# A change to a kernel

A Trainium2 kernel in raw Bass. Each change is traced through the code before it is run; then its result is given, and at the end why.

## The inputs

From the reference program:

~~~python
kernel_name = 'mk_seq_postln_d2_jaxref_r8_0b02cb'
~~~

The reference program's inputs, by name, type and shape:

~~~text
L0_attn_x: float32 [32, 256, 128]
L0_attn_W_in: float32 [256, 128]
L0_attn_conv_w: float32 [128, 4]
L0_attn_conv_b: float32 [128]
L0_attn_W_dt: float32 [128, 128]
L0_attn_b_dt: float32 [128]
L0_attn_A_log: float32 [128, 16]
L0_attn_Bp: float32 [128, 16]
L0_attn_Cp: float32 [128, 16]
L0_attn_Dp: float32 [128]
L0_attn_W_out: float32 [128, 128]
L0_ffn_w1_w: float32 [512, 128]
L0_ffn_w1_s: float32 [512]
L0_ffn_w2_w: float32 [512, 128]
L0_ffn_w2_s: float32 [512]
L0_ffn_h1_w: float32 [512, 512]
L0_ffn_h1_s: float32 [512]
L0_ffn_h2_w: float32 [512, 512]
L0_ffn_h2_s: float32 [512]
L0_ffn_w3_w: float32 [128, 512]
L0_ffn_w3_s: float32 [128]
L1_attn_Wq: float32 [128, 1024]
L1_attn_Wk: float32 [128, 1024]
L1_attn_Wv: float32 [128, 1024]
L1_attn_W_pre_th: float32 [16, 16]
L1_attn_W_post_th: float32 [16, 16]
L1_attn_mem_k: float32 [16, 4, 64]
L1_attn_mem_v: float32 [16, 4, 64]
L1_attn_head_scale_params: float32 [1, 16, 1, 1]
L1_attn_Wg: float32 [128, 1024]
L1_attn_bg: float32 [1024]
L1_attn_Wo: float32 [1024, 128]
L1_ffn_w1_w: float32 [512, 128]
L1_ffn_w1_s: float32 [512]
L1_ffn_w2_w: float32 [512, 128]
L1_ffn_w2_s: float32 [512]
L1_ffn_h1_w: float32 [512, 512]
L1_ffn_h1_s: float32 [512]
L1_ffn_h2_w: float32 [512, 512]
L1_ffn_h2_s: float32 [512]
L1_ffn_w3_w: float32 [128, 512]
L1_ffn_w3_s: float32 [128]
~~~

## The kernel

This version passes the check below. Parts that the changes do not touch are left out, as marked.

~~~python
from contextlib import ExitStack
import numpy as np
import concourse.bass as bass
from concourse import mybir
F32 = mybir.dt.float32
ALU = mybir.AluOpType
ACT = mybir.ActivationFunctionType
AXIS = mybir.AxisListType
P = 128
SEQS, SEQ = 32, 256
STATES, TAPS = 16, 4
HID = 512
HC = HID // P
HEADS, DH, MEM, TOPK = 16, 64, 4, 64
INNER = HEADS * DH
IC = INNER // P
KEYS = MEM + SEQ
QG = P // HEADS
GROUPS = SEQ // QG
QUADS = GROUPS // 4
# ... lines 21 to 27 stand in the diff
def seen_by(group):
    return MEM + QG * (group + 1)
class Room:
    def __init__(self, nc, ctx):
        self.nc, self.ctx = nc, ctx
    def sem(self, name):
        return self.ctx.enter_context(self.nc.semaphore(name))
    def sems(self, name, n):
        return [self.sem(f"{name}{i}") for i in range(n)]
    def sb(self, name, shape):
        return self.ctx.enter_context(self.nc.sbuf_tensor(name, shape, F32))
    def sbs(self, name, shape, n):
        return [self.sb(f"{name}{i}", shape) for i in range(n)]
class Root:
    STEPS = 4
# ... lines 43 to 45 left out
        self.stepped = sems.sem(name + "_stepped")
    def act_guess(self, act, k, v, y, t):
        act.activation(t, v, ACT.Ln).then_inc(self.logged, 1)
        act.wait_ge(self.logged, k + 1)
        act.activation(y, t, ACT.Exp, scale=-0.5).then_inc(self.guessed, 1)
    def pool_step(self, pool, k, v, y, t):
        pool.wait_ge(self.guessed, k + 1)
        pool.tensor_tensor(t, y, y, ALU.mult).then_inc(self.stepped, 1)
        pool.wait_ge(self.stepped, 4 * k + 1)
        pool.tensor_tensor(t, t, v, ALU.mult).then_inc(self.stepped, 1)
        pool.wait_ge(self.stepped, 4 * k + 2)
        pool.tensor_scalar(t, t, -0.5, 1.5, ALU.mult, ALU.add).then_inc(self.stepped, 1)
        pool.wait_ge(self.stepped, 4 * k + 3)
        pool.tensor_tensor(y, y, t, ALU.mult).then_inc(self.stepped, 1)
class Norm:
    def __init__(self, room, sems, name, meanmat, ident, after=None):
        self.cen, self.sq = room.sb(name + "_cen", [P, SEQ]), room.sb(name + "_sq", [P, SEQ])
        self.var, self.rs, self.t = (room.sb(f"{name}_{n}", [P, 2]) for n in ("var", "rs", "t"))
        self.meanmat, self.ident = meanmat, ident
        self.base = 0
# ... lines 66 to 116 left out
    def __init__(self, room, sems, name, banks, after=None):
        self.name = name
        self.banks = banks
        self.base = 0
# ... lines 121 to 175 left out
    def pe_hidden(self, pe, layer, m, src, made, ready=None):
# ... lines 177 to 184 left out
    def pe_h1(self, pe, k, m):
        k += self.base
        self.pe_hidden(pe, "h1", m, self.a, self.h1_made, (self.gated, 2 * k) if m == 0 else None)
    def act_h1(self, act, k, half):
        k += self.base
        act.wait_ge(self.h1_made, 2 * k + half + 1)
        o = self.banks["h1"][half]
        for m in range(2):
            mm = 2 * half + m
            last = act.activation(self.b[:, mm, :], o[:, m * SEQ:(m + 1) * SEQ], ACT.Gelu, scale=self.scale(2, mm))
        last.then_inc(self.h1_kept, 1)
    def pe_h2(self, pe, k, m):
        k += self.base
        self.pe_hidden(pe, "h2", m, self.b, self.h2_made, (self.h1_kept, 2 * k) if m == 0 else None)
    def act_h2(self, act, k, half):
        k += self.base
        act.wait_ge(self.h2_made, 2 * k + half + 1)
        o = self.banks["h2"][half]
        for m in range(2):
            mm = 2 * half + m
            last = act.activation(self.a[:, mm, :], o[:, m * SEQ:(m + 1) * SEQ], ACT.Gelu, scale=self.scale(3, mm))
        last.then_inc(self.h2_kept, 1)
# ... lines 207 to 219 left out
class Shared:
    def __init__(self, nc, ctx, d):
        room = self.room = Room(nc, ctx)
        self.d = d
        self.bank = [ctx.enter_context(nc.psum_tensor(f"bank{i}", [P, 512], F32)) for i in range(8)]
        self.x_mid = nc.dram_tensor("x_mid", [P, SEQS * SEQ], F32).ap()
        self.weights0_in, self.weights1_in = room.sem("weights0_in"), room.sem("weights1_in")
        self.ident, self.meanmat = room.sb("w_ident", [P, P]), room.sb("w_meanmat", [P, P])
# ... lines 228 to 236 left out
        self.f1 = Ffn(room, room, "f1", {k: bank[6:8] for k in ("w1", "w2", "h1", "h2", "w3")}, self.f0)
# ... lines 238 to 247 left out
def mixer_phase(nc, sh, ctx):
    d, bank, ident = sh.d, sh.bank, sh.ident
    sems, room = sh.room, Room(nc, ctx)
# ... lines 251 to 285 left out
    PERIODS = SEQS + 4
    def seq(b):
        return 0 <= b < SEQS
# ... lines 289 to 549 left out
def attention_phase(nc, sh, ctx, out):
    d, bank, ident = sh.d, sh.bank, sh.ident
    sems, room = sh.room, Room(nc, ctx)
    f1 = sh.f1
    f1.hidden(room)
    SLOT, PERIODS, KM = 8, SEQS + 2, HEADS * MEM
    BEATS = QUADS * SLOT
# ... lines 557 to 559 left out
    ROW = [sum(width(k) for k in range(g)) for g in range(GROUPS + 1)]
    ROW[GROUPS - 2:GROUPS] = ROW[GROUPS - 2] + KEYS, ROW[GROUPS - 2]
    T8 = room.sbs("T8_", [P, ROW[GROUPS]], 2)
    def pair_scores(b, g):
        at = min(ROW[g], ROW[g + 1])
        return T8[b % 2][:, at:at + min(2 * width(g), 512)]
    def scores(b, g, a=0, z=None):
        z = seen_by(g) if z is None else z
        return T8[b % 2][:, ROW[g] + a:ROW[g] + z]
    QUAD = [(30 - 2 * i, 31 - 2 * i, 2 * i, 2 * i + 1) for i in range(QUADS)]
# ... lines 570 to 582 stand in the diff
    v_tails = nc.dram_tensor("v_tails", [P, INNER], F32).ap()
    N1 = SEQ - (HALF - 1) * QG
    AT0, AT1 = room.sb("AT0", [P, HEADS, SEQ]), room.sb("AT1", [P, HEADS, N1])
# ... lines 586 to 593 stand in the diff
    peak, total, share = (room.sbs(n, [P, 4], 2) for n in ("peak", "total", "share"))
    r2, r3, x_c = room.sb("r2", [P, SEQ]), room.sb("r3", [P, SEQ]), room.sb("x_c", [P, SEQ])
    x_d = room.sbs("x_d", [P, SEQ], 2)
    hh = room.sb("hh", [P, 2 * IC])
    mkv = room.sb("mkv", [KM, 4])
    nc_ = Norm(room, sems, "nc", sh.meanmat, ident, sh.na)
    nd = Norm(room, sems, "nd", sh.meanmat, ident, sh.nb)
# ... lines 601 to 603 left out
    regrouped = [sems.sems(f"regrouped{blk}_", 4) for blk in range(2)]
    zeroed, pre_ready, mk_stage, memk_ready, wo_ready = (sems.sem(n) for n in
                                                         ("zeroed", "pre_ready", "mk_stage", "memk_ready", "wo_ready"))
    mk_root, q_root, k_root = Root(sems, "mk"), Root(sems, "q"), Root(sems, "k")
# ... lines 608 to 632 stand in the diff
        for b in range(2):
            sp.wait_ge(sh.mid_out[b], 16 * (SEQS // 2))
# ... lines 635 to 641 left out
        def regroup(b, blk):
            sp.wait_ge(s_kept, S_ALL * b + S_BEFORE[blk] + len(S_PIECES[blk]))
# ... lines 644 to 674 left out
    def tensor(pe):
# ... lines 676 to 688 left out
        def q_piece(b, c2):
            x = xb[b % NXB]
            o = FRONT[c2 % 2]
            if c2 >= 2:
                pe.wait_ge(q_kept, IC // 2 * b + c2 - 1)
            for c in range(2):
                at = (2 * c2 + c) * P
                last = pe.matmul(o[:, c * SEQ:(c + 1) * SEQ], sh.wq[:, at:at + P], x[:, MEM:], start=True, stop=True)
            last.then_inc(q_made, 1)
        def q_sum(b, c2):
# ... lines 699 to 706 left out
        def q_turn(b):
            pe.wait_ge(qn_made, b + 1)
            for t in range(2):
                last = pe.transpose(Q_TURN[:, t * HEADS:(t + 1) * HEADS], qn[:, t * P:(t + 1) * P], ident[0:HEADS, 0:HEADS])
            last.then_inc(q_turned, 1)
        def k_piece(b, t, f):
            x = xb[b % NXB]
            if t == 0 and f == 0:
                pe.wait_ge(x_loaded[b % NXB], 16 * (b // NXB + 1))
# ... lines 716 to 722 stand in the diff
            pe.wait_ge(k_scaled, 4 * b + 2 * t + c4 + 1)
            if t or c4:
# ... lines 725 to 747 stand in the diff
            if k % 2 == 0:
                pe.wait_ge(regrouped[blk][k // 2], 64 * (b + 1))
            if n:
                pe.wait_ge(t_kept, n)
            pe.matmul(MIX[:, 0:pair.shape[-1]], pre[:], pair, start=True, stop=True).then_inc(premixed, 1)
        def mix_back(b, i, j):
# ... lines 754 to 761 left out
            if g >= HALF:
                m = min(width(g), 2 * P) - P
                last = pe.matmul(at1[0:m, j * P:(j + 1) * P], scores(b, g, P, P + m), posts[j][:], start=True, stop=True)
            if g in (HALF - 1, GROUPS - 1):
                c = P if g == HALF - 1 else 2 * P
# ... lines 767 to 773 stand in the diff
                pe.wait_ge(v_kept, len(WV) * (b + 1))
# ... lines 775 to 787 stand in the diff
                if c in (0, IC - 2):
                    pe.wait_ge(ctx_gated, IC // 2 * b + (3 if c == 0 else 4))
                last = pe.matmul(BACK[0][:, 0:SEQ], sh.wo[:, c, :], gate[:, c, :], start=c == 0, stop=c == IC - 1)
# ... lines 791 to 797 left out
        def g_piece(b, c2):
            o = FRONT[c2 % 2]
            if c2 < 2 and seq(b + 1):
                pe.wait_ge(q_kept, IC // 2 * (b + 1) + c2 + 3)
            if c2 >= 2:
                pe.wait_ge(g_kept, IC // 2 * b + c2 - 1)
            for c in range(2):
                at = (2 * c2 + c) * P
                last = pe.matmul(o[:, c * SEQ:(c + 1) * SEQ], sh.wg[:, at:at + P], xb[b % NXB][:, MEM:], start=True, stop=True)
            last.then_inc(g_made, 1)
# ... lines 808 to 877 stand in the diff
                    for k in range(PAIRS):
                        if PREMIX_BEAT[blk][k] == t and seq(f):
                            premix(f, blk, k)
    def scalar(act):
# ... lines 882 to 885 left out
        act.activation(sq[0][0:KM, 0:DH], sh.mk[:, 0:DH], ACT.Square).then_inc(mk_stage, 1)
        act.wait_ge(mk_stage, 3)
        mk_root.act_guess(act, 0, mkv[:, 1:2], mkv[:, 3:4], mkv[:, 2:3])
        act.wait_ge(tail_stage, 1)
        act.activation(V_tail[:, 0:512], bank[1][:], ACT.Copy)
# ... lines 891 to 912 stand in the diff
                           K_TURN[:].rearrange("p (c t) -> p c t", c=4), ACT.Copy).then_inc(k_kept, 1)
# ... lines 914 to 927 stand in the diff
        def q_guess(b):
            act.wait_ge(q_clipped, b + 1)
            q_root.act_guess(act, b, q_sq[:], rq[:], q_t[:])
        def s_keep(b, blk, piece):
            n = S_BEFORE[blk] + piece
            act.wait_ge(s_made, S_ALL * b + n + 1)
            if n == 0:
                act.wait_ge(q_root.stepped, Root.STEPS * (b + 1))
# ... lines 936 to 945 left out
        def t_keep(b, blk, k):
            pair = pair_scores(b, PREMIX[blk][2 * k])
            act.wait_ge(premixed, 2 * PAIRS * b + PAIRS * blk + k + 1)
            act.activation(pair, MIX[:, 0:pair.shape[-1]], ACT.Copy).then_inc(t_kept, 1)
        def at_keep(b, i):
# ... lines 951 to 956 left out
            q0, two = big * QG, 2 * QG
# ... lines 958 to 964 left out
            if i == QUADS - 1:
                act.activation(AT1[0:MEM, :, 0:QG], turn(at1[0:MEM, 2 * P:3 * P]), ACT.Copy).then_inc(at_kept, 1)
        def v_keep(b, n):
            t, f = WV[n]
            act.wait_ge(v_made, len(WV) * b + n + 1)
            act.activation(V[:, t, f * 512:(f + 1) * 512], BACK[n % 2][:], ACT.Copy).then_inc(v_kept, 1)
        def g_keep(b, c2):
            act.wait_ge(g_made, IC // 2 * b + c2 + 1)
            for c in range(2):
                cc = 2 * c2 + c
                last = act.activation(gate[:, cc, :], FRONT[c2 % 2][:, c * SEQ:(c + 1) * SEQ], ACT.Tanh,
                                      bias=hh[:, IC + cc:IC + cc + 1], scale=0.5)
            last.then_inc(g_kept, 1)
# ... lines 978 to 1054 stand in the diff
                            t_keep(f, blk, k)
    def vector(dve):
        for s in sh.mixed_end:
# ... lines 1058 to 1060 left out
        dve.tensor_reduce(mkv[:, 0:1], sq[0][0:KM, 0:DH], AXIS.X, ALU.add).then_inc(mk_stage, 1)
        dve.wait_ge(mk_stage, 2)
        dve.tensor_scalar(mkv[:, 1:2], mkv[:, 0:1], NORM_EPS ** 2, None, ALU.max).then_inc(mk_stage, 1)
        dve.wait_ge(mk_root.stepped, Root.STEPS)
        dve.tensor_scalar(sq[1][0:KM, 0:P], sh.mk[:], mkv[:, 3:4], None, ALU.mult).then_inc(mk_stage, 1)
        dve.wait_ge(mk_stage, 5)
        for half in range(2):
            rows = slice(half * DH, (half + 1) * DH)
            src = bank[0][rows, 0:KM].rearrange("p (c two m) -> p c two m", two=2, m=MEM)[:, :, half, :]
            dve.tensor_copy(kT[rows, :, 0:MEM], src).then_inc(memk_ready, 1)
        dve.tensor_scalar(hh[:], sh.hv[:], 0.5, None, ALU.mult).then_inc(mk_stage, 1)
        dve.wait_ge(mk_stage, 6)
        for c in range(IC):
            last = dve.tensor_scalar(sh.wo[:, c, :], sh.wo[:, c, :], hh[:, c:c + 1], None, ALU.mult)
        last.then_inc(wo_ready, 1)
        dve.wait_ge(mixes_in, 16 * 2 * QG)
# ... lines 1077 to 1083 stand in the diff
            dve.reciprocal(share[k % 2][:], total[k % 2][:]).then_inc(shared, 1)
        def cut(b, i, j, turned_at):
            nonlocal count
            k, g = QUADS * b + i, QUAD[i][j]
# ... lines 1088 to 1124 stand in the diff
            k = QUADS * b + i
            for j, g in enumerate(QUAD[i]):
                if j % 2 == 0:
                    dve.wait_ge(masked, HALF * b + PAIR_AT[g] + 1)
                dve.max(top[k % 2][:, j, :], scores(b, g)).then_inc(ranked, 1)
                firsts[j] = count = count + 1
# ... lines 1131 to 1138 stand in the diff
                pair = [cut(b, i, j, at[j]) for j in (j0, j0 + 1)]
                while pair:
                    left = []
                    for one in pair:
                        if next(one, "ended") != "ended":
# ... lines 1144 to 1168 stand in the diff
                dve.wait_ge(g_kept, IC // 2 * (b + 1))
            view = gate[:, 2 * c2:2 * c2 + 2, :].rearrange("p c t -> p (c t)")
            dve.scalar_tensor_tensor(out=view, in0=view, scalar=1.0, in1=BACK[c2 % 2][:], op0=ALU.add,
                                     op1=ALU.mult).then_inc(ctx_gated, 1)
        for p in range(PERIODS):
            f, r, a = p, p - 1, p - 2
            for t in range(BEATS):
                slot, u = divmod(t, SLOT)
                if seq(r):
                    if u == 0:
                        ranking, steps, done = rank(r, slot), rank_steps(slot), 0
                    while done < steps * (u + 1) // SLOT:
                        next(ranking)
# ... lines 1182 to 1223 stand in the diff
        for b in range(2):
# ... lines 1225 to 1231 stand in the diff
        last.then_inc(zeroed, 1)
        mk_root.pool_step(pool, 0, mkv[:, 1:2], mkv[:, 3:4], mkv[:, 2:3])
        pool.wait_ge(mixes_in, 16 * 2 * QG)
        def share_posts(k):
            pool.wait_ge(shared, k + 1)
            if k:
# ... lines 1238 to 1248 stand in the diff
            at = ROW[g] + seen_by(g) - QG
            apart = ROW[g + 1] + seen_by(g + 1) - QG - at
            for one in range(2):
                at1 = at + one * apart
                last = pool.tensor_tensor(T8[b % 2][:, at1:at1 + QG], T8[b % 2][:, at1:at1 + QG], sh.mask[:], ALU.add)
            last.then_inc(masked, 1)
# ... lines 1255 to 1278 stand in the diff
                        if PREMIX_BEAT[blk][k] == t and seq(f):
                            hide(f, blk, k)
# ... lines 1281 to 1342 left out
~~~

## The check

Each version is built for the chip and then run in the instruction-level simulator with its race detector on. The run must end, and the outputs must be finite and agree with the reference within bounds. A version can fail by a data race, a semaphore race, a deadlock, NaN or inf, wrong values, a read of memory that it has not written, or a refusal by the build. The simulator fills memory that was never written with NaN and refuses most reads of bytes that still belong to an earlier tile.

## Change 1, to the kernel above

~~~diff
--- before.py
+++ after.py
@@ -21,7 +21,8 @@
 QK_SCALE = 10.0
 LN_EPS = 1e-5
 NORM_EPS = 1e-12
-MASKED = float(np.finfo(np.float32).min)
+LOWEST = float(np.finfo(np.float32).min)
+MASKED, CUT = LOWEST / 2, LOWEST * 0.45
 HALF = GROUPS // 2
 W_LO, W_HI = MEM + P, KEYS
 EXP_LN, SILU, GELU = "natural_log_exp_and_others", "silu_and_others", "gelu_and_others"
@@ -570,13 +571,13 @@
     PREMIX = [list(range(HALF)), [g for i in range(QUADS) for g in (30 - 2 * i, 31 - 2 * i)]]
     PAIR_AT = {g: (blk * HALF + k) // 2 for blk in range(2) for k, g in enumerate(PREMIX[blk])}
     SN = room.sb("SN", [P, HEADS, KEYS])
-    qz = room.sb("qz", [P, HEADS, SEQ])
+    qT = room.sb("qT", [P, IC, SEQ])
     kT = room.sb("kT", [P, IC, KEYS])
-    ktok = room.sb("ktok", [P, INNER])
+    ktok = room.sbs("ktok", [P, INNER], 2)
     sq = room.sbs("sq", [P, 512], 2)
     qn = room.sb("qn", [HEADS, SEQ])
     q_sq, q_t, rq = (room.sb(n, [P, 2 * HEADS]) for n in ("q_sq", "q_t", "rq"))
-    k_sq, k_t, rk = (room.sb(n, [P, HEADS]) for n in ("k_sq", "k_t", "rk"))
+    k_sq, k_t, rk = (room.sbs(n, [P, HEADS], 2) for n in ("k_sq", "k_t", "rk"))
     V, V2 = room.sb("V", [P, 2, INNER]), room.sb("V2", [MEM, INNER])
     gate = room.sb("gate", [P, IC, SEQ])
     x_tail, V_tail = gate[:, 0, 0:SEQS * MEM], SN[:].rearrange("p h t -> p (h t)")[:, 0:INNER]
@@ -586,8 +587,8 @@
     AT2 = room.sb("AT2", [MEM, HEADS, QG])
     NXB = 3
     xb = room.sbs("xb", [P, MEM + SEQ], NXB)
-    E = room.sbs("E", [P, KEYS], 4)
-    W = room.sbs("W", [P, KEYS], 2)
+    off = room.sbs("off", [P, KEYS], 4)
+    W = room.sbs("W", [P, KEYS], 4)
     neg = room.sbs("neg", [P, P], 2)
     posts = room.sbs("posts", [P, P], 4)
     top = room.sbs("top", [P, 4, 8], 2)
@@ -608,25 +609,54 @@
     q_made, q_squared, q_kept, q_summed = (sems.sem(n) for n in ("q_made", "q_squared", "q_kept", "q_summed"))
     qn_made, q_turned, q_clipped = (sems.sem(n) for n in ("qn_made", "q_turned", "q_clipped"))
     k_made, k_squared, k_reduced, k_clipped = (sems.sem(n) for n in ("k_made", "k_squared", "k_reduced", "k_clipped"))
+    k_raw, k_folded = sems.sem("k_raw"), sems.sem("k_folded")
     k_scaled, k_turned, k_kept = (sems.sem(n) for n in ("k_scaled", "k_turned", "k_kept"))
     s_made, s_kept = sems.sem("s_made"), sems.sem("s_kept")
     premixed, t_kept, masked = sems.sem("premixed"), sems.sem("t_kept"), sems.sem("masked")
     ranked, peaked, turned, e_made, shared = (sems.sem(n) for n in ("ranked", "peaked", "turned", "e_made", "shared"))
+    limited, off_made, cut_made = sems.sems("limited", 4), sems.sem("off_made"), sems.sem("cut_made")
     posts_made, back_mixed, at_kept = sems.sem("posts_made"), sems.sem("back_mixed"), sems.sem("at_kept")
     v_made, v_kept, g_made, g_kept = (sems.sem(n) for n in ("v_made", "v_kept", "g_made", "g_kept"))
     attended, ctx_gated, wo_made, r2_made = (sems.sem(n) for n in ("attended", "ctx_gated", "wo_made", "r2_made"))
     KEPT = [sum(3 + (k in (0, QUADS - 1)) for k in range(i)) for i in range(QUADS + 1)]
     AT_KEEPS = KEPT[QUADS]
-    S_PIECES = [[range(h, min(h + 3, HEADS)) for h in range(0, HEADS, 3)], [range(h, h + 1) for h in range(HEADS)]]
+    S_PIECES = [[range(h + half, min(h + 6, HEADS), 2) for h in range(0, HEADS, 6) for half in range(2)],
+                [range(h, h + 1) for h in range(HEADS)]]
     S_BEFORE = (0, len(S_PIECES[0]))
     S_ALL = len(S_PIECES[0]) + len(S_PIECES[1])
-    PREMIX_BEAT = [list(range(35, 51, 2)), [51, 53, 54, 56, 57, 59, 60, 62]]
+    PREMIX_BEAT = [list(range(36, 52, 2)), [51, 53, 54, 56, 57, 59, 60, 62]]
     PAIRS = HALF // 2
     FRONT, MIX, ATB, BACK = bank[0:3], bank[3], bank[4:6], bank[6:8]
     K_TURN, Q_SUMS, Q_TURN = FRONT[2], FRONT[2], FRONT[2]
     WV = [(t, f) for t in range(2) for f in range(2)]
     TURNED = [g for g in range(GROUPS) if seen_by(g) > TOPK and seen_by(g) - TOPK + 1 < TOPK]
     WHOLE = [g for g in range(GROUPS) if seen_by(g) <= TOPK]
+    CUTS = [[i for i in range(QUADS) if QUAD[i][j] not in WHOLE] for j in range(4)]
+    def limit(g):
+        below = seen_by(g) - TOPK + 1
+        return (True, below) if below < TOPK else (False, TOPK)
+    def rank_steps(i, wide_only=False):
+        n = 5
+        for g in QUAD[i][:2] if wide_only else QUAD[i]:
+            if g not in WHOLE:
+                turn, nth = limit(g)
+                n += turn + 2 * ((nth - 1) // 8)
+        return n
+    def cuts_before(b, i, j):
+        order = [QUAD[x][y] for x in range(QUADS) for y in range(4) if QUAD[x][y] not in WHOLE]
+        return b * len(order) + order.index(QUAD[i][j])
+    WIDE_CUT = [-(-rank_steps(i, True) * SLOT // rank_steps(i)) for i in range(QUADS)]
+    WIDE_EXP = [u + 1 for u in WIDE_CUT]
+    NARROW_CUT, NARROW_EXP, SHARE, MIX_BACK, AT_KEEP = SLOT, SLOT + 2, SLOT + 4, SLOT + 5, SLOT + 9
+    LAST_MIX, LAST_KEEP = (5, 6), 7
+    ATTEND, GATE, WO, R2 = (8, 10, 11, 13), (9, 11, 12, 14), 15, 16
+    Q, Q_SUM, Q_KEPT, QT, Q_CLIP, Q_ROOT = (15, 16, 18, 20), (17, 18, 20, 21), 22, 23, 24, 27
+    MEAN1, CEN1, VAR1, LIFT1, SPREAD1, END1 = 17, 18, 19, 20, 22, 24
+    GATES, S_SET, X_SET = (22, 22, 24, 25), 22, 26
+    W1, W2, GATED, H1, H1_KEPT, H2, H2_KEPT = 24, 26, (27, 28), 29, (31, 33), 36, (38, 40)
+    W3, R3, MEAN2, CEN2, VAR2, LIFT2, SPREAD2, END2 = 42, 45, 46, 47, 48, 49, 51, 53
+    V_BEATS = (52, 54, 57, 60)
+    S0, S1 = (28, 30, 32), 41
     def seq(b):
         return 0 <= b < SEQS
     def sync(sp):
@@ -716,7 +746,7 @@
                 if b:
                     pe.wait_ge(s_kept, S_ALL * b)
             if t:
-                pe.wait_ge(k_scaled, 4 * b + f + 1)
+                pe.wait_ge(k_raw, 4 * b + f + 1)
             pe.matmul(FRONT[f][:], x[:, MEM + t * P:MEM + (t + 1) * P], sh.wk[:, f * 512:(f + 1) * 512],
                       start=True, stop=True).then_inc(k_made, 1)
         def k_turn(b, t, c4):
@@ -725,23 +755,25 @@
                 pe.wait_ge(k_kept, 4 * b + 2 * t + c4)
             for c in range(4):
                 at = (4 * c4 + c) * P
-                last = pe.transpose(K_TURN[:, c * P:(c + 1) * P], ktok[:, at:at + P], ident[:])
+                last = pe.transpose(K_TURN[:, c * P:(c + 1) * P], ktok[t][:, at:at + P], ident[:])
             last.then_inc(k_turned, 1)
         def score(b, blk, piece):
             n = S_BEFORE[blk] + piece
-            o = FRONT[n % 3]
             if n == 0:
                 pe.wait_ge(q_clipped, b + 1)
                 pe.wait_ge(q_kept, IC // 2 * (b + 1))
                 if b:
                     pe.wait_ge(g_kept, IC // 2 * b)
-            if n >= 3:
-                pe.wait_ge(s_kept, S_ALL * b + n - 2)
+            if n >= 2:
+                pe.wait_ge(s_kept, S_ALL * b + n - 1)
             w = W_LO if blk == 0 else W_HI
-            for j, h in enumerate(S_PIECES[blk][piece]):
-                last = pe.matmul(o[:, j * w:(j + 1) * w], qz[:, h, blk * P:(blk + 1) * P], kT[:, h // 2, 0:w],
-                                 start=True, stop=True)
-            last.then_inc(s_made, 1)
+            for j, even in enumerate(S_PIECES[blk][piece]):
+                for half in range(2):
+                    rows = slice(half * DH, (half + 1) * DH)
+                    last = pe.matmul(FRONT[(n + half) % 3][:, j * w:(j + 1) * w], qT[rows, even // 2, blk * P:(blk + 1) * P],
+                                     kT[rows, even // 2, 0:w], start=True, stop=True)
+                    if j == len(S_PIECES[blk][piece]) - 1:
+                        last.then_inc(s_made, 1)
         def premix(b, blk, k):
             pair = pair_scores(b, PREMIX[blk][2 * k])
             n = 2 * PAIRS * b + PAIRS * blk + k
@@ -767,7 +799,7 @@
                 last = pe.matmul(at1[0:MEM, 2 * P:3 * P], scores(b, g, c, c + MEM), posts[j][:], start=True, stop=True)
             last.then_inc(back_mixed, 1)
         def attend(b, c2):
-            o = BACK[c2 % 2]
+            o, cols = BACK[c2 % 2], lambda h: slice(h * DH, (h + 1) * DH)
             if c2 == 0:
                 pe.wait_ge(at_kept, AT_KEEPS * (b + 1))
                 pe.wait_ge(memv_in, 32 * (b + 1))
@@ -775,13 +807,13 @@
             if c2 >= 2:
                 pe.wait_ge(ctx_gated, IC // 2 * b + c2 - 1)
             for c in range(2):
-                for half in range(2):
-                    h = 2 * (2 * c2 + c) + half
-                    out_ = o[half * DH:(half + 1) * DH, c * SEQ:(c + 1) * SEQ]
-                    cols = slice(h * DH, (h + 1) * DH)
-                    pe.matmul(out_, V[:, 0, cols], AT0[:, h, :], start=True, stop=False)
-                    pe.matmul(out_[:, SEQ - N1:SEQ], V[:, 1, cols], AT1[:, h, :], start=False, stop=False)
-                    last = pe.matmul(out_[:, SEQ - QG:SEQ], V2[:, cols], AT2[:, h, :], start=False, stop=True)
+                tiles = [(o[half * DH:(half + 1) * DH, c * SEQ:(c + 1) * SEQ], 2 * (2 * c2 + c) + half) for half in range(2)]
+                for out_, h in tiles:
+                    pe.matmul(out_, V[:, 0, cols(h)], AT0[:, h, :], start=True, stop=False)
+                for out_, h in tiles:
+                    pe.matmul(out_[:, SEQ - N1:SEQ], V[:, 1, cols(h)], AT1[:, h, :], start=False, stop=False)
+                for out_, h in tiles:
+                    last = pe.matmul(out_[:, SEQ - QG:SEQ], V2[:, cols(h)], AT2[:, h, :], start=False, stop=True)
             last.then_inc(attended, 1)
         def project_out(b):
             for c in range(IC):
@@ -808,70 +840,68 @@
         for p in range(PERIODS):
             f, r, a = p, p - 1, p - 2
             for t in range(BEATS):
-                slot, u = divmod(t, SLOT)
                 if t in (0, 1) and seq(f):
                     k_piece(f, 0, t)
-                if t in (2, 3) and seq(a):
-                    mix_back(a, QUADS - 1, 2 * (t - 2))
-                    mix_back(a, QUADS - 1, 2 * (t - 2) + 1)
-                if 12 <= t < 16 and seq(r):
-                    mix_back(r, 0, t - 12)
-                if slot >= 2 and 2 <= u < 6 and seq(r):
-                    mix_back(r, slot - 1, u - 2)
+                if t in ATTEND and seq(a):
+                    attend(a, ATTEND.index(t))
+                if t in LAST_MIX and seq(a):
+                    mix_back(a, QUADS - 1, 2 * LAST_MIX.index(t))
+                    mix_back(a, QUADS - 1, 2 * LAST_MIX.index(t) + 1)
+                for i in range(QUADS - 1):
+                    if 0 <= t - SLOT * i - MIX_BACK < 4 and seq(r):
+                        mix_back(r, i, t - SLOT * i - MIX_BACK)
                 if t in (7, 8) and seq(f):
                     k_turn(f, 0, t - 7)
-                    k_piece(f, 1, t - 7)
-                if t in (6, 8, 10, 11) and seq(a):
-                    attend(a, (6, 8, 10, 11).index(t))
-                if t in (14, 15) and seq(f):
-                    k_turn(f, 1, t - 14)
-                if t == 13 and seq(a):
+                if t in (2, 3) and seq(f):
+                    k_piece(f, 1, t - 2)
+                if t in (12, 13) and seq(f):
+                    k_turn(f, 1, t - 12)
+                if t == WO and seq(a):
                     project_out(a)
-                if t in (15, 16, 18, 20) and seq(f):
-                    q_piece(f, (15, 16, 18, 20).index(t))
-                if t in (17, 18, 20, 21) and seq(f):
-                    q_sum(f, (17, 18, 20, 21).index(t))
-                if t == 16 and seq(a):
+                if t in Q and seq(f):
+                    q_piece(f, Q.index(t))
+                if t in Q_SUM and seq(f):
+                    q_sum(f, Q_SUM.index(t))
+                if t == MEAN1 and seq(a):
                     pe.wait_ge(r2_made, a + 1)
                     nc_.pe_mean(pe, BACK[1], r2[:])
-                if t == 18 and seq(a):
+                if t == VAR1 and seq(a):
                     nc_.pe_var(pe, a, BACK[1])
-                if t == 21 and seq(a):
+                if t == SPREAD1 and seq(a):
                     nc_.pe_spread(pe, a, BACK[1])
-                if t in (22, 24, 25) and seq(r):
-                    for c2 in ((0, 1) if t == 22 else (t - 22,)):
+                for c2 in range(IC // 2):
+                    if t == GATES[c2] and seq(r):
                         g_piece(r, c2)
-                if t == 23 and seq(a):
+                if t == QT and seq(f):
+                    q_turn(f)
+                if t == W1 and seq(a):
                     pe.wait_ge(nc_.normed, nc_.base + a + 1)
                     f1.pe_w1(pe, 0, x_c[:])
                     f1.pe_w1(pe, 1, x_c[:])
-                if t == 24 and seq(f):
-                    q_turn(f)
-                if t == 25 and seq(a):
+                if t == W2 and seq(a):
                     for half in range(2):
                         pe.wait_ge(f1.silu_made, 2 * (f1.base + a) + half + 1)
                         f1.pe_w2(pe, half, x_c[:])
-                if 28 <= t < 32 and seq(a):
-                    f1.pe_h1(pe, a, t - 28)
-                if 27 <= t < 33 and seq(f):
-                    score(f, 0, t - 27)
-                if 35 <= t < 39 and seq(a):
-                    f1.pe_h2(pe, a, t - 35)
-                if t == 41 and seq(a):
+                if H1 <= t < H1 + HC and seq(a):
+                    f1.pe_h1(pe, a, t - H1)
+                if t in S0 and seq(f):
+                    score(f, 0, 2 * S0.index(t))
+                if H2 <= t < H2 + HC and seq(a):
+                    f1.pe_h2(pe, a, t - H2)
+                if t == W3 and seq(a):
                     f1.pe_w3(pe, a)
-                if 40 <= t < 48 and seq(f):
-                    score(f, 1, 2 * (t - 40))
-                    score(f, 1, 2 * (t - 40) + 1)
-                if t == 43 and seq(a):
+                if S1 <= t < S1 + 8 and seq(f):
+                    score(f, 1, 2 * (t - S1))
+                if t == MEAN2 and seq(a):
                     pe.wait_ge(f1.added, f1.base + a + 1)
                     nd.pe_mean(pe, BACK[1], r3[:])
-                if t == 45 and seq(a):
+                if t == VAR2 and seq(a):
                     nd.pe_var(pe, a, BACK[1])
-                if t == 48 and seq(a):
+                if t == SPREAD2 and seq(a):
                     nd.pe_spread(pe, a, BACK[1])
-                if t in (50, 52, 55, 58) and seq(r):
-                    n = (50, 52, 55, 58).index(t)
-                    if n == 0 and seq(a):
+                if t in V_BEATS and seq(r):
+                    n = V_BEATS.index(t)
+                    if n == 1 and seq(a):
                         pe.wait_ge(nd.normed, nd.base + a + 1)
                     v_piece(r, n)
                 for blk in range(2):
@@ -891,22 +921,27 @@
         act.activation(V_tail[:, 512:], bank[2][:], ACT.Copy).then_inc(tail_stage, 1)
         act.wait_ge(zeroed, 2)
         act.wait_ge(wo_ready, 1)
-        def exps(b, i):
+        def exps(b, i, pair):
             k = QUADS * b + i
             act.wait_ge(peaked, k + 1)
-            for j, g in enumerate(QUAD[i]):
-                n = seen_by(g)
-                if g in WHOLE:
-                    act.activation(scores(b, g), scores(b, g), ACT.Exp, bias=peak[k % 2][:, j:j + 1],
-                                   accum_out=total[k % 2][:, j:j + 1]).then_inc(e_made, 1)
-                else:
-                    act.activation(E[j][:, 0:n], scores(b, g), ACT.Exp, bias=peak[k % 2][:, j:j + 1]).then_inc(e_made, 1)
+            for j in (2 * pair, 2 * pair + 1):
+                g = QUAD[i][j]
+                if g not in WHOLE:
+                    act.wait_ge(cut_made, cuts_before(b, i, j) + 1)
+                act.activation(scores(b, g), scores(b, g), ACT.Exp, bias=peak[k % 2][:, j:j + 1],
+                               accum_out=total[k % 2][:, j:j + 1]).then_inc(e_made, 1)
         def k_square(b, t, f):
-            act.wait_ge(k_made, 4 * b + 2 * t + f + 1)
+            n = 4 * b + 2 * t + f
+            act.wait_ge(k_made, n + 1)
+            if n >= 2:
+                act.wait_ge(k_reduced, n - 1)
             act.activation(sq[f][:], FRONT[f][:], ACT.Square).then_inc(k_squared, 1)
+            if t == 0 and b:
+                act.wait_ge(k_turned, 4 * b)
+            act.activation(ktok[t][:, f * 512:(f + 1) * 512], FRONT[f][:], ACT.Copy).then_inc(k_raw, 1)
         def k_guess(b, t):
             act.wait_ge(k_clipped, 2 * b + t + 1)
-            k_root.act_guess(act, 2 * b + t, k_sq[:], rk[:], k_t[:])
+            k_root.act_guess(act, 2 * b + t, k_sq[t][:], rk[t][:], k_t[t][:])
         def k_keep(b, t, c4):
             act.wait_ge(k_turned, 4 * b + 2 * t + c4 + 1)
             act.activation(kT[:, 4 * c4:4 * c4 + 4, MEM + t * P:MEM + (t + 1) * P],
@@ -914,14 +949,12 @@
         def q_keep(b, c2):
             o = FRONT[c2 % 2]
             act.wait_ge(q_made, IC // 2 * b + c2 + 1)
+            if c2 == 0:
+                act.wait_ge(k_reduced, 4 * (b + 1))
             if c2 >= 2:
                 act.wait_ge(q_summed, IC // 2 * b + c2 - 1)
             act.activation(sq[c2 % 2][:], o[:], ACT.Square).then_inc(q_squared, 1)
-            for half in range(2):
-                rows = slice(half * DH, (half + 1) * DH)
-                dst = qz[rows, 4 * c2:4 * c2 + 4, :].rearrange("p (c two) t -> p c two t", two=2)[:, :, half, :]
-                last = act.activation(dst, o[rows, :].rearrange("p (c t) -> p c t", c=2), ACT.Copy)
-            last.then_inc(q_kept, 1)
+            act.activation(qT[:, 2 * c2:2 * c2 + 2, :], o[:].rearrange("p (c t) -> p c t", c=2), ACT.Copy).then_inc(q_kept, 1)
         def qn_keep(b):
             act.wait_ge(q_summed, IC // 2 * (b + 1))
             act.activation(qn[:], Q_SUMS[0:HEADS, 0:SEQ], ACT.Copy).then_inc(qn_made, 1)
@@ -978,77 +1011,69 @@
         for p in range(PERIODS):
             f, r, a = p, p - 1, p - 2
             for t in range(BEATS):
-                slot, u = divmod(t, SLOT)
-                if t in (0, 1) and seq(f):
-                    k_square(f, 0, t)
-                if u == 1 and slot not in (3, 4) and seq(r):
-                    if slot == 5:
-                        act.preload_act_table_set(EXP_LN)
-                    exps(r, slot)
-                if t == 3 and seq(f):
-                    k_guess(f, 0)
-                if t == 4 and seq(a):
+                if t < 4 and seq(f):
+                    k_square(f, t // 2, t % 2)
+                if t == NARROW_EXP - SLOT and seq(a):
+                    exps(a, QUADS - 1, 1)
+                for i in range(QUADS):
+                    if t == SLOT * i + WIDE_EXP[i] and seq(r):
+                        exps(r, i, 0)
+                    if t == SLOT * i + NARROW_EXP and seq(r):
+                        exps(r, i, 1)
+                    if t == SLOT * i + AT_KEEP and seq(r):
+                        at_keep(r, i)
+                if t in (5, 9) and seq(f):
+                    k_guess(f, t // 9)
+                if t == LAST_KEEP and seq(a):
                     at_keep(a, QUADS - 1)
                 if t in (7, 8) and seq(f):
                     k_keep(f, 0, t - 7)
-                    k_square(f, 1, t - 7)
-                if t == 10 and seq(f):
-                    k_guess(f, 1)
-                if t in (14, 15) and seq(f):
-                    k_keep(f, 1, t - 14)
-                if t in (15, 16, 18, 20) and seq(f):
-                    q_keep(f, (15, 16, 18, 20).index(t))
-                if t == 16 and seq(r):
-                    at_keep(r, 0)
-                if slot >= 2 and u == 6 and seq(r):
-                    at_keep(r, slot - 1)
-                if t == 18 and seq(a):
+                if t in (12, 13) and seq(f):
+                    k_keep(f, 1, t - 12)
+                if t in Q and seq(f):
+                    q_keep(f, Q.index(t))
+                if t == CEN1 and seq(a):
                     nc_.act_square(act, a)
-                if t == 20 and seq(a):
+                if t == LIFT1 and seq(a):
                     nc_.act_root(act, a)
-                if t == 22 and seq(f):
+                if t == Q_KEPT and seq(f):
                     qn_keep(f)
-                if t == 22:
+                if t == S_SET:
                     act.preload_act_table_set(SILU)
-                    if seq(r):
-                        g_keep(r, 0)
-                        g_keep(r, 1)
-                if t == 23 and seq(a):
+                for c2 in range(IC // 2):
+                    if t == GATES[c2] and seq(r):
+                        g_keep(r, c2)
+                if t == W1 and seq(a):
                     f1.act_silu(act, a, 0)
                     f1.act_silu(act, a, 1)
-                if t in (24, 25) and seq(r):
-                    g_keep(r, t - 22)
-                if t == 26:
+                if t == X_SET:
                     act.preload_act_table_set(EXP_LN)
-                    if seq(f):
-                        q_guess(f)
-                    if seq(r):
-                        exps(r, 3)
-                if t == 30 and seq(a):
-                    act.preload_act_table_set(GELU)
-                    f1.act_h1(act, a, 0)
-                if t == 32 and seq(a):
-                    f1.act_h1(act, a, 1)
-                if t == 34:
-                    act.preload_act_table_set(EXP_LN)
-                    if seq(r):
-                        exps(r, 4)
-                if 27 <= t < 33 and seq(f):
-                    s_keep(f, 0, t - 27)
-                if t == 37 and seq(a):
-                    act.preload_act_table_set(GELU)
-                    f1.act_h2(act, a, 0)
-                if t == 39 and seq(a):
-                    f1.act_h2(act, a, 1)
-                if 40 <= t < 48 and seq(f):
-                    s_keep(f, 1, 2 * (t - 40))
-                    s_keep(f, 1, 2 * (t - 40) + 1)
-                if t == 44 and seq(a):
+                if t == Q_ROOT and seq(f):
+                    q_guess(f)
+                if t in S0 and seq(f):
+                    s_keep(f, 0, 2 * S0.index(t))
+                    s_keep(f, 0, 2 * S0.index(t) + 1)
+                if t in H1_KEPT and seq(a):
+                    if t == H1_KEPT[0]:
+                        act.preload_act_table_set(GELU)
+                    f1.act_h1(act, a, H1_KEPT.index(t))
+                    if t == H1_KEPT[1]:
+                        act.preload_act_table_set(EXP_LN)
+                if t in H2_KEPT and seq(a):
+                    if t == H2_KEPT[0]:
+                        act.preload_act_table_set(GELU)
+                    f1.act_h2(act, a, H2_KEPT.index(t))
+                    if t == H2_KEPT[1]:
+                        act.preload_act_table_set(EXP_LN)
+                if S1 <= t < S1 + 8 and seq(f):
+                    s_keep(f, 1, 2 * (t - S1))
+                    s_keep(f, 1, 2 * (t - S1) + 1)
+                if t == CEN2 and seq(a):
                     nd.act_square(act, a)
-                if t == 47 and seq(a):
+                if t == LIFT2 and seq(a):
                     nd.act_root(act, a)
-                if t in (50, 52, 55, 58) and seq(r):
-                    v_keep(r, (50, 52, 55, 58).index(t))
+                if t in V_BEATS and seq(r):
+                    v_keep(r, V_BEATS.index(t))
                 for blk in range(2):
                     for k in range(PAIRS):
                         if PREMIX_BEAT[blk][k] == t and seq(f):
@@ -1077,7 +1102,6 @@
         dve.tensor_scalar(pre[:], pre[:], QK_SCALE, None, ALU.mult).then_inc(pre_ready, 1)
         count = 0
         def share_out(k):
-            dve.wait_ge(ranked, count)
             dve.wait_ge(e_made, 4 * (k + 1))
             if k >= 2:
                 dve.wait_ge(posts_made, 4 * (k - 1))
@@ -1088,37 +1112,27 @@
             n, s, best = seen_by(g), scores(b, g), top[k % 2][:, j, :]
             if g in WHOLE:
                 return
-            below = n - TOPK + 1
-            turn = below < TOPK
-            nth = below if turn else TOPK
-            base, work = s, W[j % 2][:, 0:n]
-            found = firsts[j]
+            turn, nth = limit(g)
+            base, work = s, W[j][:, 0:n]
+            found, rounds = firsts[j], (nth - 1) // 8
             if turn:
                 base = neg[g % 2][:, 0:n]
                 dve.wait_ge(turned, turned_at)
                 dve.wait_ge(peaked, k + 1)
-                dve.max(best, base).then_inc(ranked, 1)
-                found = count = count + 1
+                dve.max(best, base).then_inc(ranked if rounds else limited[j], 1)
+                found = count = count + (1 if rounds else 0)
                 yield
             src = base
-            for _ in range((nth - 1) // 8):
+            for done in range(1, rounds + 1):
                 dve.wait_ge(ranked, found)
-                dve.match_replace(work, best, src, MASKED).then_inc(ranked, 1)
+                dve.match_replace(work, best, src, LOWEST).then_inc(ranked, 1)
                 removed = count = count + 1
                 yield
                 dve.wait_ge(ranked, removed)
-                dve.max(best, work).then_inc(ranked, 1)
-                found = count = count + 1
+                dve.max(best, work).then_inc(ranked if done < rounds else limited[j], 1)
+                found = count = count + (1 if done < rounds else 0)
                 src = work
                 yield
-            at = (nth - 1) % 8
-            dve.wait_ge(e_made, 4 * k + j + 1)
-            dve.wait_ge(ranked, found)
-            dve.scalar_tensor_tensor(out=s, in0=base, scalar=best[:, at:at + 1], in1=E[j][:, 0:n],
-                                     op0=ALU.is_le if turn else ALU.is_ge, op1=ALU.mult,
-                                     accum_out=total[k % 2][:, j:j + 1]).then_inc(ranked, 1)
-            count += 1
-            yield
         firsts = [0] * 4
         def rank(b, i):
             nonlocal count
@@ -1131,8 +1145,6 @@
                 yield
             dve.wait_ge(ranked, count)
             dve.tensor_scalar(peak[k % 2][:], top[k % 2][:, :, 0], -1.0, None, ALU.mult).then_inc(peaked, 1)
-            if k:
-                share_out(k - 1)
             yield
             for j0 in (0, 2):
                 at = [len(TURNED) * b + 1 + (TURNED.index(g) if g in TURNED else 0) for g in QUAD[i]]
@@ -1144,25 +1156,6 @@
                             left.append(one)
                             yield
                     pair = left
-        def rank_steps(i):
-            n = 5
-            for g in QUAD[i]:
-                if g not in WHOLE:
-                    below = seen_by(g) - TOPK + 1
-                    n += (2 + 2 * ((below - 1) // 8)) if below < TOPK else (1 + 2 * ((TOPK - 1) // 8))
-            return n
-        def k_reduce(b, t, f):
-            dve.wait_ge(k_squared, 4 * b + 2 * t + f + 1)
-            dve.tensor_reduce(k_sq[:, f * 8:(f + 1) * 8], sq[f][:].rearrange("p (h d) -> p h d", d=DH), AXIS.X,
-                              ALU.add).then_inc(k_reduced, 1)
-        def k_scale(b, t, f):
-            if f == 0:
-                dve.wait_ge(k_root.stepped, Root.STEPS * (2 * b + t + 1))
-                if b or t:
-                    dve.wait_ge(k_turned, 4 * b + 2 * t)
-            by_head = lambda x: x.rearrange("p (h d) -> p h d", d=DH)
-            dve.tensor_tensor(by_head(ktok[:, f * 512:(f + 1) * 512]), by_head(FRONT[f][:]),
-                              rk[:, f * 8:(f + 1) * 8].unsqueeze(2).to_broadcast([P, 8, DH]), ALU.mult).then_inc(k_scaled, 1)
         def gate_ctx(b, c2):
             dve.wait_ge(attended, IC // 2 * b + c2 + 1)
             if c2 == 0:
@@ -1182,42 +1175,37 @@
                         done += 1
                     if u == SLOT - 1 and next(ranking, "ended") != "ended":
                         raise AssertionError("a ranking longer than counted")
-                if t in (1, 2) and seq(f):
-                    k_reduce(f, 0, t - 1)
-                if t in (5, 6) and seq(f):
-                    k_scale(f, 0, t - 5)
-                if t in (8, 9) and seq(f):
-                    k_reduce(f, 1, t - 8)
-                if t in (12, 13) and seq(f):
-                    k_scale(f, 1, t - 12)
-                if t in (7, 9, 11, 12) and seq(a):
-                    gate_ctx(a, (7, 9, 11, 12).index(t))
-                if t == 15 and seq(a):
+                if t == SHARE - SLOT and seq(a):
+                    share_out(QUADS * a + QUADS - 1)
+                for i in range(QUADS - 1):
+                    if t == SLOT * i + SHARE and seq(r):
+                        share_out(QUADS * r + i)
+                if t in GATE and seq(a):
+                    gate_ctx(a, GATE.index(t))
+                if t == R2 and seq(a):
                     dve.wait_ge(wo_made, a + 1)
                     dve.tensor_tensor(r2[:], BACK[0][:, 0:SEQ], xb[a % NXB][:, MEM:], ALU.add).then_inc(r2_made, 1)
-                if t == 17 and seq(a):
+                if t == CEN1 and seq(a):
                     nc_.dve_centre(dve, a, BACK[1], r2[:])
-                if t == 19 and seq(a):
+                if t == LIFT1 and seq(a):
                     nc_.dve_lift(dve, a, BACK[1])
-                if t == 22 and seq(a):
+                if t == END1 and seq(a):
                     nc_.dve_finish(dve, a, BACK[1], x_c[:])
-                if t == 25 and seq(f):
+                if t == Q_CLIP and seq(f):
                     dve.wait_ge(q_turned, f + 1)
                     dve.tensor_scalar(q_sq[:], Q_TURN[:, 0:2 * HEADS], NORM_EPS ** 2, None, ALU.max).then_inc(q_clipped, 1)
-                if t in (26, 27) and seq(a):
-                    f1.dve_gate(dve, a, t - 26)
-                if t == 42 and seq(a):
+                if t in GATED and seq(a):
+                    f1.dve_gate(dve, a, GATED.index(t))
+                if t == R3 and seq(a):
                     f1.dve_add(dve, a, x_c[:], r3[:])
-                if t == 44 and seq(a):
+                if t == CEN2 and seq(a):
                     nd.dve_centre(dve, a, BACK[1], r3[:])
-                if t == 46 and seq(a):
+                if t == LIFT2 and seq(a):
                     nd.dve_lift(dve, a, BACK[1])
-                if t == 49 and seq(a):
+                if t == END2 and seq(a):
                     if a >= 2:
                         dve.wait_ge(y_out[a % 2], 16 * (a // 2))
                     nd.dve_finish(dve, a, BACK[1], x_d[a % 2][:])
-            if r == SEQS - 1:
-                share_out(QUADS * SEQS - 1)
     def gpsimd(pool):
         for s in sh.mixed_end:
             pool.wait_ge(s, 1)
@@ -1225,7 +1213,7 @@
             pool.wait_ge(sh.mid_out[b], 16 * (SEQS // 2))
         pool.memset(pre[:], 0.0)
         pool.memset(post[:], 0.0).then_inc(zeroed, 1)
-        for x in (*T8, AT0, AT1, AT2, qz):
+        for x in (*T8, AT0, AT1, AT2):
             pool.memset(x[:], 0.0) if x in T8 else pool.memset(x[:].rearrange("p h t -> p (h t)"), 0.0)
         for x in xb:
             last = pool.memset(x[:, 0:MEM], 0.0)
@@ -1238,11 +1226,44 @@
                 pool.wait_ge(back_mixed, 4 * k)
             for j in range(4):
                 pool.tensor_scalar(posts[j][:], post[:], share[k % 2][:, j:j + 1], 1.0, ALU.mult, ALU.mult).then_inc(posts_made, 1)
-        def turn(b, i):
+        def cut_off(b, i, pair):
+            for j in (2 * pair, 2 * pair + 1):
+                g = QUAD[i][j]
+                if g in WHOLE:
+                    continue
+                turn, nth = limit(g)
+                n, at = seen_by(g), (nth - 1) % 8
+                base = neg[g % 2][:, 0:n] if turn else scores(b, g)
+                least = top[i % 2][:, j, at:at + 1]
+                pool.wait_ge(limited[j], len(CUTS[j]) * b + CUTS[j].index(i) + 1)
+                pool.tensor_scalar(off[j][:, 0:n], base, least, CUT, ALU.is_gt if turn else ALU.is_lt, ALU.mult).then_inc(off_made, 1)
+                pool.wait_ge(off_made, cuts_before(b, i, j) + 1)
+                pool.tensor_tensor(scores(b, g), scores(b, g), off[j][:, 0:n], ALU.add).then_inc(cut_made, 1)
+        def turn_over(b, i):
             for g in QUAD[i][2:]:
                 if g in TURNED:
                     pool.wait_ge(masked, HALF * b + PAIR_AT[g] + 1)
                     pool.tensor_scalar(neg[g % 2][:, 0:seen_by(g)], scores(b, g), -1.0, 1.0, ALU.mult, ALU.mult).then_inc(turned, 1)
+        FOLDS = 6
+        def k_reduce(b, t, f):
+            n = 4 * b + 2 * t + f
+            pool.wait_ge(k_squared, n + 1)
+            s = sq[f][:].rearrange("p (h d) -> p h d", d=DH)
+            for k in range(FOLDS):
+                w = DH >> (k + 1)
+                if k:
+                    pool.wait_ge(k_folded, (FOLDS - 1) * n + k)
+                if k < FOLDS - 1:
+                    pool.tensor_tensor(s[:, :, 0:w], s[:, :, 0:w], s[:, :, w:2 * w], ALU.add).then_inc(k_folded, 1)
+                else:
+                    pool.tensor_tensor(k_sq[t][:, f * 8:(f + 1) * 8].unsqueeze(2), s[:, :, 0:1], s[:, :, 1:2], ALU.add).then_inc(k_reduced, 1)
+        def k_scale(b, t, f):
+            pool.wait_ge(k_raw, 4 * b + 2 * t + f + 1)
+            if f == 0:
+                pool.wait_ge(k_root.stepped, Root.STEPS * (2 * b + t + 1))
+            by_head = ktok[t][:, f * 512:(f + 1) * 512].rearrange("p (h d) -> p h d", d=DH)
+            pool.tensor_tensor(by_head, by_head, rk[t][:, f * 8:(f + 1) * 8].unsqueeze(2).to_broadcast([P, 8, DH]),
+                               ALU.mult).then_inc(k_scaled, 1)
         def hide(b, blk, k):
             g = PREMIX[blk][2 * k]
             pool.wait_ge(t_kept, 2 * PAIRS * b + PAIRS * blk + k + 1)
@@ -1255,24 +1276,35 @@
         for p in range(PERIODS):
             f, r, a = p, p - 1, p - 2
             for t in range(BEATS):
-                slot, u = divmod(t, SLOT)
-                if u == 1:
-                    if slot == 0 and seq(a):
-                        share_posts(QUADS * a + QUADS - 1)
-                    if slot and seq(r):
-                        share_posts(QUADS * r + slot - 1)
-                    if seq(r):
-                        turn(r, slot)
-                if t in (2, 9) and seq(f):
-                    pool.wait_ge(k_reduced, 4 * f + 2 * (t // 9) + 2)
-                    pool.tensor_scalar(k_sq[:], k_sq[:], NORM_EPS ** 2, 1.0, ALU.max, ALU.mult).then_inc(k_clipped, 1)
-                if t in (4, 11) and seq(f):
-                    k_root.pool_step(pool, 2 * f + t // 11, k_sq[:], rk[:], k_t[:])
-                if t == 20 and seq(a):
+                if t == NARROW_CUT - SLOT and seq(a):
+                    cut_off(a, QUADS - 1, 1)
+                for i in range(QUADS):
+                    if t == SLOT * i + 1 and seq(r):
+                        turn_over(r, i)
+                    if t == SLOT * i + WIDE_CUT[i] and seq(r):
+                        cut_off(r, i, 0)
+                    if t == SLOT * i + NARROW_CUT and seq(r):
+                        cut_off(r, i, 1)
+                    if t == SLOT * i + SHARE and seq(r):
+                        share_posts(QUADS * r + i)
+                if t == SHARE - SLOT and seq(a):
+                    share_posts(QUADS * a + QUADS - 1)
+                if t in (1, 3) and seq(f):
+                    for half in range(2):
+                        k_reduce(f, t // 3, half)
+                    n = 2 * f + t // 3
+                    pool.wait_ge(k_reduced, 2 * n + 2)
+                    pool.tensor_scalar(k_sq[t // 3][:], k_sq[t // 3][:], NORM_EPS ** 2, 1.0, ALU.max, ALU.mult).then_inc(k_clipped, 1)
+                if t in (5, 9) and seq(f):
+                    one = t // 9
+                    k_root.pool_step(pool, 2 * f + one, k_sq[one][:], rk[one][:], k_t[one][:])
+                    k_scale(f, one, 0)
+                    k_scale(f, one, 1)
+                if t == LIFT1 and seq(a):
                     nc_.pool_root(pool, a)
-                if t == 26 and seq(f):
+                if t == Q_ROOT and seq(f):
                     q_root.pool_step(pool, f, q_sq[:], rq[:], q_t[:])
-                if t == 47 and seq(a):
+                if t == LIFT2 and seq(a):
                     nd.pool_root(pool, a)
                 for blk in range(2):
                     for k in range(PAIRS):
~~~

### Trace

1. The hunks in order:
- Constants: `MASKED` becomes `LOWEST / 2`; `CUT` is added.
- Buffers: `qz` becomes `qT` (half the size); `ktok` and `k_sq/k_t/rk` are doubled; `E` becomes `off`; `W` goes from 2 to 4.
- Semaphores: `k_raw, k_folded, limited[4], off_made, cut_made`. New `S_PIECES`, and beat tables `WIDE_CUT ... S1`.
- PE: `k_piece` waits `k_raw`; `score` issues two half-row matmul streams over FRONT; `attend` is reordered; the beat schedule is rewritten.
- ACT: `exps` is split by pair and works in place; `k_square` also copies to `ktok`; `q_keep` makes one copy; new beats.
- DVE: the final masking multiply, `k_reduce` and `k_scale` are removed; `share_out` moves to its own beats.
- Pool: `cut_off`, `k_reduce` and `k_scale` are added; the `qz` memset is removed; new beats.

2. Constants. Can the additions overflow? A masked score is about 0.5 LOWEST, and adding `CUT` gives 0.95 LOWEST, still finite. Exp of it gives 0. In the turned case `is_gt` on `neg` marks scores below the threshold; in the other case `is_lt` marks them directly. Ties stay, as they did with `is_le` / `is_ge`. Closed.

3. Space. Per partition, `qT` saves 8192 bytes. `ktok` adds 4096, the small k tiles 192, and `W` 2 * 1040 = 2080. The net is 1824 bytes less. Closed.

4. The k pipeline. `k_piece(b, 1, f)` waits `k_raw >= 4b+f+1`, raised by the copy out of FRONT[f], which follows the square on ACT. In Pool `k_reduce`, w = 32, 16, 8, 4, 2 and then a last add of two columns, which sums 64 values. The waits `5n + k` match the five `k_folded` increments per call. `k_square` waits `k_reduced >= n-1`, so sq[f] of n-2 has been consumed. `q_keep` at c2 = 0 waits `k_reduced >= 4(b+1)`. The rewrite of `ktok` waits `k_turned >= 4b`. All of these have sources at earlier beats: squares at 0 to 3, folds at 1 and 3, roots at 5 and 9, turns at 7, 8, 12 and 13. Closed.

5. `score`. Pieces are [0,2,4], [1,3,5], [6,8,10], [7,9,11], [12,14], [13,15], and then single heads. Half 0 goes to FRONT[n%3] and half 1 to FRONT[(n+1)%3]. Do two row tiles share a bank? The Trainium skill (PSUM page) makes that a collision, but within one call the banks differ. For n = 2, banks 2 and 0 are written after `s_kept >= S_ALL*b + 1`, so piece 0 has left bank 0. For n = 4, banks 1 and 2 need pieces 1 and 2 kept, which is 3 = n-1. Closed by `pe.wait_ge(s_kept, S_ALL * b + n - 1)`. The body of `s_keep` is left out; its addressing of stepped ranges cannot be read.

6. Ranking and cutting. `rank_steps` counts 4 maxes + 1 peak + `turn + 2*rounds` per cut group, the same as the yields. For i = 0 it is 33, for i = 4 it is 41, for i = 7 it is 62. `WIDE_CUT` is 8, 8, 8, 8, 7, 6, 5, 5. For i = 7 the wide cut falls at beat 61 and the wide exp at 62, both below 64. `limited[j]` follows the last max; Pool then writes `off`, waits `off_made`, writes the scores and raises `cut_made`, and ACT waits for that. The order of cuts on Pool matches `cuts_before`. `neg` is rewritten at 8i+1, after the narrow cut at 8i. Closed.

7. `top`, `total` and `peak` are reused at k+2. `share_out(k)` at 8i+12 waits `e_made >= 4(k+1)`, behind `cut_made`, and DVE starts rank k+2 at 8i+16. Closed.

8. Do all scheduled beats exist? QG = 128/16 = 8, GROUPS = 32, QUADS = 8, SLOT = 8, so BEATS = 64 and t runs from 0 to 63. The offsets are `SLOT, SLOT + 2, SLOT + 4, SLOT + 5, SLOT + 9` = 8, 10, 12, 13, 17.
- Narrow cut: i = 6 at 56; i = 7 would be 64 and is carried as `NARROW_CUT - SLOT` = 0 for `a`.
- Narrow exp: i = 6 at 58; i = 7 is carried to 2.
- Share: i = 6 at 60; i = 7 is carried to 4.
- Mix back: `0 <= t - SLOT * i - MIX_BACK < 4`. For i = 0 it is beats 13 to 16, for i = 3 beats 37 to 40, for i = 6 beats 61, 62, 63 and 64. Beat 64 does not exist.
- At keep: `t == SLOT * i + AT_KEEP`. For i = 0 it is 17, for i = 5 it is 57, for i = 6 it is 65. Beat 65 does not exist.

9. Is the missing work carried into the next period? On PE the only carried mix is `mix_back(a, QUADS - 1, ...)` at beats 5 and 6, i = 7 alone. On ACT the only carried keep is `at_keep(a, QUADS - 1)` at `LAST_KEEP = 7`. So `mix_back(b, 6, 3)` and `at_keep(b, 6)` are issued for no sequence. The old schedule had them: `slot >= 2 and 2 <= u < 6` at slot 7 gave beats 58 to 61, and `u == 6` gave 62.

10. What waits on them? For b = 0, `back_mixed` after quads 0 to 5 is 24, and quad 6 adds 3, giving 27. In period 1 + 1 at beat 4, Pool runs `share_posts(7)`, which does `pool.wait_ge(back_mixed, 4 * k)` = 28. The next increment could come only from PE's `mix_back(0, 7, 0)` at beat 5. Its own waits lie in left-out lines; if it waits for quad 7's posts, as its operand `posts[j]` requires, the two wait on each other here.

11. Does a stop follow without those unseen lines? `attend(a, 0)` at beat 8 does `pe.wait_ge(at_kept, AT_KEEPS * (b + 1))`. `KEPT` gives quads 0 and 7 four keeps and the others three, so `AT_KEEPS` = 26. With `at_keep(0, 6)` never issued, 23 arrive by then. ACT's next `at_keep` is `at_keep(1, 0)` at beat 17 of that period. Before it stand `k_keep(f, 1, ...)` at 12 and `q_keep` at 15, which need PE's `k_turn` at 12 and `q_piece` at 15, both behind `attend` in PE order. No later keep can fill the gap. The cycle PE -> ACT -> PE is closed.

12. Remaining places. `exps(r, 2, 0)` at beat 25 falls between the SILU and EXP_LN preloads, and `exps(r, 3, 0)` at 33 inside GELU. The Trainium skill (ScalarE page) says a back-end pass puts loads before activations that need them, so this would mainly cost time. `attend` interleaves its two column halves, each with its own start flag in its own quadrants. Since the skill's zero region is per bank and quadrant, they do not disturb each other.

13. Weighing. The data orders traced hold. The certain fault is the overrun of `MIX_BACK` and `AT_KEEP` for quad 6 beyond beat 63, which leaves `back_mixed` at 27 of 28 and `at_kept` short of 26 for the very first sequence. It is met on every schedule, before any output of the attention phase. The forecast is a deadlock in the third period of that phase.

Verdict before the run: it deadlocks (chance of passing: 3 in 100).

### Result

The version deadlocked.

~~~text
DeadlockException: Deadlock detected!
simulate(): machine quiescent with 19 timeline(s) still parked — deadlock:
  core 0 I-10387: parked on SemWait { wait: SyncWait { sync_type: semaphore, id: 231, ant_name: Some("posts_made"), wait_mode: sem_ge_imm, wait_value: Some(29), wait_reg: None }, receive_overhead_ns: 12 }
  core 0 I-22639: parked on SemWait { wait: SyncWait { sync_type: semaphore, id: 232, ant_name: Some("back_mixed"), wait_mode: sem_ge_imm, wait_value: Some(32), wait_reg: None }, receive_overhead_ns: 8 }
  core 0 I-32804: parked on SemWait { wait: SyncWait { sync_type: semaphore, id: 238, ant_name: Some("attended"), wait_mode: sem_ge_imm, wait_value: Some(1), wait_reg: None }, receive_overhead_ns: 11 }
  core 0 I-56075: parked on SemWait { wait: SyncWait { sync_type: semaphore, id: 232, ant_name: Some("back_mixed"), wait_mode: sem_ge_imm, wait_value: Some(28), wait_reg: None }, receive_overhead_ns: 35 }
[cut]
~~~

## Trying a fix

Steps 8 to 11 found this fault: beats 64 and 65 do not exist, so `mix_back(b, 6, 3)` and `at_keep(b, 6)` are never issued. The printed waits `back_mixed` 28, `posts_made` 29 and `attended` 1 match that omission. A repair can carry both calls into the next period for `a`.

~~~diff
--- before.py
+++ after.py
@@ -851,4 +851,6 @@
                     if 0 <= t - SLOT * i - MIX_BACK < 4 and seq(r):
                         mix_back(r, i, t - SLOT * i - MIX_BACK)
+                    if 0 <= t + BEATS - SLOT * i - MIX_BACK < 4 and seq(a):
+                        mix_back(a, i, t + BEATS - SLOT * i - MIX_BACK)
                 if t in (7, 8) and seq(f):
                     k_turn(f, 0, t - 7)
@@ -1025,4 +1027,6 @@
                 if t in (5, 9) and seq(f):
                     k_guess(f, t // 9)
+                if t + BEATS == SLOT * (QUADS - 2) + AT_KEEP and seq(a):
+                    at_keep(a, QUADS - 2)
                 if t == LAST_KEEP and seq(a):
                     at_keep(a, QUADS - 1)
~~~

The fourth mix of quad 6 now runs at beat 0 and its keep at beat 1, before `share_posts` of quad 7 at beat 4 and its mixes at 5 and 6. `back_mixed` can reach 28 and `at_kept` 26, with no call doubled and no space added. The risk is a fault hidden so far: the stepped heads in the left-out lines of `s_keep`, or an `Exp` under another table set. These seem less likely than a pass. Chance of passing: 77 in 100.

The patched version passed the check.

The run confirms the missing mix and keep of quad 6: with both carried into the next period the check passes, though the version was not run on a chip. The patch cures the fault and adds no wait of its own beyond those inside the two calls. It gives up no part of the change. The two hunks were tested together only, so neither is proven alone. No other printed item runs past its period uncarried: quad 7's narrow cut, narrow exp and share already have a branch for `a`.

## Why change 1 failed

A wait for at least a count can pass only if the program issues enough increments, and enough of them do not themselves stand behind that wait, through an engine's order or through other waits. Before the change, `slot` and `u` from `divmod(t, SLOT)` placed the mixes and keeps of quads 1 to 6 inside a slot that exists. Quad 0 had fixed beats 12 to 16, and quad 7 was carried to beats 2 to 4 for `a`, so no beat fell past the period.

A chip would hang too: the increment is absent from the program, and the Trainium skill's page on debugging hangs lists unsatisfiable semaphore waits as a cause.

The trace in hindsight. The forecast was right, and steps 8 to 10 decided it. Step 10 left PE's wait open because its body is left out; the parked `posts_made` 29 likely settles that. Step 11's 23 is only an upper bound: it counts the four keeps of `at_keep(0, 7)`, which likely never run because ACT parks there on `back_mixed` 32, and that leaves 19 against 26. The shortage it names is real, but the message shows no `at_kept` stop in its printed part; PE likely parks at beat 5, before `attend`. Step 5 rested on the left-out body of `s_keep`, and step 12 on the table loads; the patched version leaves both as they were and passes.

To carry over. When a beat table with fixed offsets replaces a schedule inside a loop of fixed length, compute the last beat of every item, not just the last item, and check that each one past the end is carried into the next period.
